# A change to a kernel

A Trainium2 kernel in raw Bass. Each change is traced through the code before it is run; then its result is given, and at the end why.

## The inputs

From the reference program:

~~~python
kernel_name = 'mk_conv_preact_d2_conv_nchw128_r4_cb332c'
~~~

The reference program's inputs, by name, type and shape:

~~~text
x: float32 [1, 32, 56, 56]
L0_conv_b_rel_table: float32 [169, 4]
L0_conv_b_qkv_w: float32 [96, 32]
L0_conv_b_proj_w: float32 [32, 32]
L0_conv_b_proj_b: float32 [32]
L0_conv_b_ln_g: float32 [32]
L0_conv_b_ln_b: float32 [32]
L0_conv_b_fc1_w: float32 [128, 32]
L0_conv_b_fc1_b: float32 [128]
L0_conv_b_fc2_w: float32 [32, 128]
L0_conv_b_fc2_b: float32 [32]
L0_conv_g_rel_table: float32 [3969, 4]
L0_conv_g_qkv_w: float32 [96, 32]
L0_conv_g_proj_w: float32 [32, 32]
L0_conv_g_proj_b: float32 [32]
L0_conv_g_ln_g: float32 [32]
L0_conv_g_ln_b: float32 [32]
L0_conv_g_fc1_w: float32 [128, 32]
L0_conv_g_fc1_b: float32 [128]
L0_conv_g_fc2_w: float32 [32, 128]
L0_conv_g_fc2_b: float32 [32]
L1_conv_W_enc: float32 [32, 256]
L1_conv_b_enc: float32 [256]
L1_conv_log_dt: float32 [256]
L1_conv_A_log_real: float32 [256, 4]
L1_conv_A_imag: float32 [256, 4]
L1_conv_C_real: float32 [256, 4]
L1_conv_C_imag: float32 [256, 4]
L1_conv_D: float32 [256]
L1_conv_W_glu: float32 [256, 512]
L1_conv_b_glu: float32 [512]
L1_conv_ln_gamma: float32 [256]
L1_conv_ln_beta: float32 [256]
L1_conv_W_dec: float32 [256, 32]
L1_conv_b_dec: float32 [32]
~~~

## The kernel

This version passes the check below. Parts that the changes do not touch are left out, as marked.

~~~python
from contextlib import ExitStack
import numpy as np
import concourse.bass as bass
from concourse import mybir
ALU = mybir.AluOpType
ACT = mybir.ActivationFunctionType
AX = mybir.AxisListType
F32 = mybir.dt.float32
F16 = mybir.dt.float16
C = 32
IMG = 56
PX = IMG * IMG
HEADS, HD = 4, 8
E = 128
DM = 256
TAPS = 16
N2 = 4
CW = 448
NCH = PX // CW
TT = 112
TPC = CW // TT
ZH = C + 1
ZC = 2 * ZH + 1
SIDE = {"b": 7, "g": 8}
PI = float(np.pi)
SEGMENTS = ((0, 1), (1, 4), (4, 7))
def columns(names):
    at, where = 0, {}
    for name, width in names:
        where[name] = (at, width)
        at += width
    return where, at
SHAPE_CONSTS = [("ident", 128), ("blockmean", 128), ("mean256", 128), ("center", 128), ("ident_rep", 96),
                ("qlo", 1), ("klo", 1)]
STAGE = [("wq", 128), ("wk", 128), ("wv", 32), ("wp", 32), ("fc1", 128), ("fc2t", 96), ("fc1_b", 1),
# ... lines 36 to 38 left out
CONST_AT, CONST_W = columns(SHAPE_CONSTS)
STAGE_AT, STAGE_W = columns(STAGE)
S4D_AT, S4D_W = columns(S4D)
def vit_s4d_kernel(nc, x, x_win, consts, pick, stage_b, stage_g, s4d, w_glu, tab_b, tab_g, out):
    with ExitStack() as ctx:
        def sb(name, shape, dt=F32):
            return ctx.enter_context(nc.sbuf_tensor(name, shape, dt))
        def sem(name):
            return ctx.enter_context(nc.semaphore(name))
        ps = ctx.enter_context(nc.psum_tensor("ps", [128, 8, 512], F32))
# ... lines 49 to 84 left out
        sq = sb("sq", [128, 448])
        lnv = sb("lnv", [128, 448])
        rstd = sb("rstd", [128, 448])
        eps = sb("eps", [128, 1])
        neghalf = sb("neghalf", [128, 32])
        yn = sb("yn", [128, 448])
        wpr = {k: sb("wpr_" + k, [32, HEADS, 4, HD]) for k in "bg"}
        wpx = {k: sb("wpx_" + k, [128, 2, 32]) for k in "bg"}
        pbc = {k: sb("pbc_" + k, [128, 1]) for k in "bg"}
        im = {k: sb("im_" + k, [128, 96]) for k in "bg"}
        aff = {k: sb("aff_" + k, [128, 96]) for k in "bg"}
        affz = {k: sb("affz_" + k, [128, 2, 96]) for k in "bg"}
        cvec = {k: sb("cvec_" + k, [96, 1]) for k in "bg"}
        center16 = sb("center16", [64, 32], F16)
        x1 = sb("x1", [96, PX])
        stats = sb("stats", [96, 2, NCH, 6])
        mv = sb("mv", [96, 2, 2])
        gr = sb("gr", [96, 2, 2])
        tk = sb("tk", [128, 40, 8])
        vre = sb("vre", [128, TAPS, 8])
        vim = sb("vim", [128, TAPS, 8])
        tmp = sb("tmp", [128, 4, 8, 8])
        arg = sb("arg", [128, 16])
        sc = sb("sc", [128, 16])
        taps = sb("taps", [128, 2, TAPS])
        ksum = sb("ksum", [128, TAPS, 4])
        cum = sb("cum", [128, 2, TAPS])
        edge = sb("edge", [128, 2, TAPS])
        ybias = sb("ybias", [128, 2])
        zero16 = sb("zero16", [128, TAPS])
        gt = sb("gt", [128, 2, TAPS * C])
        gw = sb("gw", [128, 4, 256])
        gw_hi = sb("gw_hi", [128, 4, 256], F16)
        gw_lo = sb("gw_lo", [128, 4, 256], F16)
        PAD = TAPS
        u4hi = sb("u4hi", [128, PAD + PX + 4], F16)
        u4lo = sb("u4lo", [128, PAD + PX + 4], F16)
        gy_hi = (qs, ks)
        ptv = pt
        gy = [[ptv[:, b, 512 * a:512 * a + CW] for a in range(2)] for b in range(2)]
        sg = [ptv[:, 0, 1024 + 512 * a:1024 + 512 * a + CW] for a in range(2)]
        ag = [ptv[:, 1, 1024 + 512 * a:1024 + 512 * a + CW] for a in range(2)]
        prv = pr
        rr = [[prv[:, b, 512 * a:512 * a + CW] for a in range(2)] for b in range(2)]
        prh = prv[:, 2, :].bitcast(F16)
        rr_hi = [[prh[:, 512 * (2 * b + a):512 * (2 * b + a) + CW] for a in range(2)] for b in range(2)]
        rr_lo = [[prh[:, 2048 + 512 * (2 * b + a):2048 + 512 * (2 * b + a) + CW] for a in range(2)] for b in range(2)]
        rsq = [[prv[:, b, 1024 + 512 * a:1024 + 512 * a + CW] for a in range(2)] for b in range(2)]
        vmv = vm_buf[:, :].bitcast(F16)
        gy_lo = [vmv[:, a * PX:(a + 1) * PX] for a in range(2)]
        wdg = sb("wdg", [128, 2, 32])
        wdc = sb("wdc", [128, 2, ZH])
        wdc_hl = sb("wdc_hl", [128, 2, 2 * ZH], F16)
        zs = sb("zs", [TT, 2, TPC, ZH])
        dcst = sb("dcst", [32, 1])
        var1 = sb("var1", [TT, 2, TPC])
        veps1 = sb("veps1", [TT, 2, TPC])
        rs1 = sb("rs1", [TT, 2, TPC])
        zt = sb("zt", [TT, 2, TPC, C])
        osb = u32[0:32, :]
        s_cst, s_pb, s_pg, s_par, s_wg = (sem(n) for n in ("consts_in", "par_b_in", "par_g_in", "s4d_in", "wglu_in"))
        s_x = [sem(f"x_half{i}_in") for i in range(2)]
        s_tab = {k: sem("bias_in_" + k) for k in "bg"}
        s_btz = sem("bias_zeroed")
        s_bt = {k: sem("bias_split_" + k) for k in "bg"}
        s_prep = sem("weights_prepared_dve")
        s_ws = {k: sem("qkv_split_" + k) for k in "bg"}
        s_fold = {k: sem("fold_mm_" + k) for k in "bg"}
        s_affz = {k: sem("ff_weights_by_strip_" + k) for k in "bg"}
        s_folded = {k: sem("folded_" + k) for k in "bg"}
        s_gn = sem("group_norm_dve")
        s_uhi = {k: sem("u_hi_" + k) for k in "bgs"}
        s_ulo = {k: sem("u_lo_" + k) for k in "bgs"}
        s_ulop = {k: sem("u_lo_by_pool_" + k) for k in "bg"}
        s_qk = {k: sem("qk_mm_" + k) for k in "bg"}
        s_qkhi = {k: sem("qk_hi_" + k) for k in "bg"}
        s_qks = {k: sem("qk_split_" + k) for k in "bg"}
        s_v = {k: sem("v_mm_" + k) for k in "bg"}
        s_vm = {k: sem("v_out_" + k) for k in "bg"}
        s_p1 = {k: sem("scores_mm_" + k) for k in "bg"}
        s_mx = {k: sem("row_max_" + k) for k in "bg"}
        s_mxt = {k: sem("row_max_turned_" + k) for k in "bg"}
        s_mxe = {k: sem("row_max_spread_" + k) for k in "bg"}
        s_p2 = {k: sem("turned_scores_mm_" + k) for k in "bg"}
        s_exp = {k: sem("exp_" + k) for k in "bg"}
        s_pv = {k: sem("pv_mm_" + k) for k in "bg"}
        s_ln = {k: sem("row_sum_log_" + k) for k in "bg"}
        s_rec = {k: sem("row_inverse_" + k) for k in "bg"}
        s_wpr = sem("proj_spread")
        s_const = sem("attention_constants")
        s_rstd = {k: sem("ln_rstd_" + k) for k in "bg"}
        s_img = {k: sem("image_order_" + k) for k in "bg"}
        s_on = {k: sem("attention_out_" + k) for k in "bg"}
        s_pj = {k: sem("proj_mm_" + k) for k in "bg"}
        s_sq = {k: sem("ln_square_" + k) for k in "bg"}
        s_var = {k: sem("ln_var_mm_" + k) for k in "bg"}
        s_lnv = {k: sem("ln_var_log_" + k) for k in "bg"}
        s_yn = {k: sem("ln_out_" + k) for k in "bg"}
        s_ff = {k: sem("ff_mm_" + k) for k in "bg"}
        s_x1 = sem("x1_ready")
        s_act = sem("tap_act")
        s_pool = sem("tap_pool")
        s_tapin = sem("tap_reciprocal")
        s_angles = sem("tap_angles")
        s_abs = sem("tap_abs")
        s_gnr = sem("group_norm_rstd")
        s_rs1 = sem("s4d_ln_power")
        s_neg = sem("minus_half_ready")
        s_sel = sem("sel_in")
        s_xr = sem("x_image_in")
        s_ffo = sem("stage_b_out")
        s_vmz = sem("values_zeroed")
        s_mxz = sem("row_max_zeroed")
        s_eps = sem("eps_ready")
        s_fill = sem("fill_ready")
        s_u32 = sem("u_float32")
        s_u32b = sem("u_float32_by_act")
        s_taps = sem("taps_ready")
        s_gt = sem("tap_weights_t")
        s_gtm = sem("tap_weights_mm")
        s_gwc = sem("tap_weights_copied")
        s_gws = sem("tap_weights_split")
        s_wgs = sem("wglu_split")
        s_we = sem("wenc_split")
        s_edge = sem("edge_terms")
        s_wd = sem("dec_scaled")
        s_wdm = sem("dec_fold_mm")
        s_wdc = sem("dec_centered")
        s_padz = sem("pad_zeroed")
        s_shhi = [sem(f"shifted_hi_in{i}") for i in range(len(SEGMENTS))]
        s_shlo = [sem(f"shifted_lo_in{i}") for i in range(len(SEGMENTS))]
        s_shpool = [sem(f"shifted_lo_by_pool_in{i}") for i in range(len(SEGMENTS))]
        s_first = sem("first_shifted_hi")
        s_cv = sem("conv_mm")
        s_cve = sem("conv_edge_added")
        s_g32 = sem("gelu_f32")
        s_ghi = sem("gelu_hi")
        s_glo = sem("gelu_lo")
        s_gg = sem("glu_gate_mm")
        s_ga = sem("glu_value_mm")
        s_gh = sem("enc_mm")
        s_sg = sem("sigmoid")
        s_ag = sem("gated")
        s_r = sem("residual_sum")
        s_rhi = sem("residual_hi")
        s_rlo = sem("residual_lo_by_dve")
        s_rlop = sem("residual_lo_by_pool")
        s_rq = sem("residual_square")
        s_r2 = sem("residual_square_sum")
        s_z = sem("dec_mm")
        s_m2 = sem("mean_square_copied")
        s_t1 = sem("token_stats")
        s_zt = sem("dec_scaled_rows")
        s_zb = sem("dec_back_mm")
        s_o = sem("out_ready")
        s_out = sem("out_stored")
        def const(name, rows=128):
            a, w = CONST_AT[name]
            return cst[0:rows, a:a + w]
        def weight(k, name, rows=128, first=0):
            a, w = STAGE_AT[name]
            return par[k][first:rows, a:a + w]
        def s4(name, rows=128):
            a, w = S4D_AT[name]
            return p1[0:rows, a:a + w]
        def geometry(k):
            s = SIDE[k]
            n = IMG // s
            return s, s * s, n, s * IMG
        strips = {"b": [[(0, 0, 8), (1, 0, 8)], [(2, 0, 8), (3, 0, 8)], [(4, 0, 8), (5, 0, 8)],
                        [(6, 0, 4), (6, 4, 4)], [(7, 0, 4), (7, 4, 4)]],
                  "g": [[(0, 0, 7), (1, 0, 7)], [(2, 0, 7), (3, 0, 7)], [(4, 0, 7), (5, 0, 7)],
                        [(6, 0, 4), (6, 4, 3)]]}
        groups = {k: len(strips[k]) for k in "bg"}
        def rows_of(k, g):
            return sorted({r for r, _, _ in strips[k][g]})
        def wide(k, g):
            return strips[k][g][0][2]
        def group_of(k, r):
            return next(g for g in range(groups[k]) if r in rows_of(k, g))
        def ln_rows(k, g):
            first = 64 * (g % 2)
            return slice(first, first + 64)
        def halves_of(k, g):
            return ((0, 4), (4, wide(k, g))) if wide(k, g) > 4 else ((0, wide(k, g)),)
        def halves_done(k, g):
            return sum(len(halves_of(k, i)) for i in range(g + 1))
        def half_index(k, g, half):
            return halves_done(k, g - 1) + half
        def tiles_for(k, g):
            return 2 * rows_of(k, g)[-1] + 2
        def rows_done(k, g):
            return rows_of(k, g)[-1] + 1
        def ring_uses(k):
            uses = [("v", 0)]
            for g in range(groups[k]):
                if g >= 1:
                    uses += [("n", g - 1)] + [("f", r) for r in rows_of(k, g - 1)]
                if g < groups[k] - 1:
                    uses.append(("v", g + 1))
            uses += [("n", groups[k] - 1)] + [("f", r) for r in rows_of(k, groups[k] - 1)]
            return uses
        ring = {k: {u: i for i, u in enumerate(ring_uses(k))} for k in "bg"}
        def ring_bank(k, use):
            return ps[:, 4 + ring[k][use] % 2, :]
        def qk_bank(k, i):
            return ps[:, 4 + i % 4 if i < 8 else i % 2, :]
        def decoded(n):
            bank = 6 if n < NCH - 1 else GATE[0]
            return ps[0:TT, bank, 0:TPC * ZC].rearrange("p (t c) -> p t c", c=ZC)
        GATE, VALUE, ENC = (4, 0), (5, 1), (2, 3)
        def squares(n):
            return decoded(n)[:, :, 2 * ZH] if n < NCH - 1 else ps[0:TT, VALUE[0], 0:TPC]
        BACK = 7
        def ff_done_sem(k):
            return s_ffo if k == "b" else s_x1
        def wait_ring_free(eng, k, use):
            i = ring[k][use] - 2
            if i < 0:
                eng.wait_ge(s_qks[k], 7 + i)
                return
            kind, n = ring_uses(k)[i]
            eng.wait_ge({"v": s_vm[k], "n": s_lnv[k], "f": ff_done_sem(k)}[kind], n + 1)
        block = ctx.enter_context(nc.Block())
        @block.sync
        def _(sp):
            for half in range(2):
                c = slice(half * PX // 2, (half + 1) * PX // 2)
                for i in range(2):
                    sp.dma_start(x1[32 * i:32 * i + 32, c], x_win[:, c]).then_inc(s_x[half], 16)
            sp.dma_start(sel[:, :], pick).then_inc(s_sel, 16)
            for k, tab in (("b", tab_b), ("g", tab_g)):
                s, T, n, cw = geometry(k)
                if k == "g":
                    sp.wait_ge(s_bt["b"], 2)
                for y in range(s):
                    sp.dma_start(bias32[y * s:(y + 1) * s, :, 0:T],
                                 tab[:, :, (s - 1 - y) * s:(s - 1 - y) * s + T]).then_inc(s_tab[k], 16)
            for i in range(3):
                sp.dma_start(xr[32 * i:32 * i + 32, :], x).then_inc(s_xr, 16)
            sp.wait_ge(s_padz, 1)
            for seg, (first, last) in enumerate(SEGMENTS):
                sp.wait_ge(s_uhi["s"], last)
                for s in range(0 if seg else 2, 4):
                    sp.dma_start(u4hi[32 * s:32 * s + 32, PAD + s + first * CW:PAD + s + last * CW],
                                 ust["s"][0:32, first * CW:last * CW]).then_inc(s_shhi[seg], 16)
                sp.wait_ge(s_ulo["s"], last)
                for s in range(2, 4):
                    sp.dma_start(u4lo[32 * s:32 * s + 32, PAD + s + first * CW:PAD + s + last * CW],
                                 ust["s"][32:64, first * CW:last * CW]).then_inc(s_shlo[seg], 16)
            for n in range(NCH):
                sp.wait_ge(s_o, n + 1)
                sp.dma_start(out[:, n * CW:(n + 1) * CW], osb[:, n * CW:(n + 1) * CW]).then_inc(s_out, 16)
            sp.wait_ge(s_out, 16 * NCH)
        @block.gpsimd
        def _(pool):
            steps = [0]
            def step(ins):
                steps[0] += 1
                ins.then_inc(s_pool, 1)
                pool.wait_ge(s_pool, steps[0])
            pool.dma_start(p1[:, :], s4d).then_inc(s_par, 16)
            pool.dma_start(par["g"][:, :], stage_g).then_inc(s_pg, 16)
            nc.gpsimd.memset(bt["b"][:, :, :], 0.0)
            nc.gpsimd.memset(bt["g"][:, :, :], 0.0).then_inc(s_btz, 1)
            nc.gpsimd.memset(neghalf[:, :], -0.5).then_inc(s_neg, 1)
            nc.gpsimd.memset(ust["b"][:, PX:PX + 16], 0.0)
            nc.gpsimd.memset(eps[:, :], 1e-5).then_inc(s_eps, 1)
            nc.gpsimd.memset(mx[:, :, :], 0.0).then_inc(s_mxz, 1)
            nc.gpsimd.memset(vm_buf[:, 0:2048], 0.0).then_inc(s_vmz, 1)
            nc.gpsimd.memset(u4hi[:, 0:PAD + 4], 0.0)
            nc.gpsimd.memset(u4lo[:, 0:PAD + 4], 0.0).then_inc(s_padz, 1)
            pool.wait_ge(s_padz, 1)
            def term(i):
                return tk[:, i, :]
            def mul(o, a, b):
                step(nc.gpsimd.tensor_tensor(o, a, b, ALU.mult))
            def add(o, a, b, op=ALU.add):
                step(nc.gpsimd.tensor_tensor(o, a, b, op))
            def ts(o, a, s1, s2=None, op0=ALU.mult, op1=None):
                if s2 is None:
                    step(nc.gpsimd.tensor_scalar(o, a, s1, None, op0))
                else:
                    step(nc.gpsimd.tensor_scalar(o, a, s1, s2, op0, op1))
            def pair(a):
                return a.rearrange("p (a n) -> p a n", a=2)
            dt_b = tk[:, 0, 0:2].unsqueeze(2).broadcast_to([128, 2, N2])
            pool.wait_ge(s_par, 16)
            pool.wait_ge(s_act, 2)
            mul(pair(term(3)), pair(s4("a_imag")), dt_b)
            ts(arg[:, 0:8], term(3), 0.5)
            ts(arg[:, 8:16], term(3), 0.5, PI / 2, ALU.mult, ALU.add)
            turns = tk[:, 8:10, :].rearrange("p a n -> p (a n)")
            part = tk[:, 10:12, :].rearrange("p a n -> p (a n)")
            MAGIC = float(3 << 22)
            ts(turns, arg[:, :], 1.0 / (2 * PI))
            ts(turns, turns, MAGIC, None, ALU.add)
            ts(turns, turns, MAGIC, None, ALU.subtract)
            ts(part, turns, 6.28125)
            add(arg[:, :], arg[:, :], part, ALU.subtract)
            ts(part, turns, 2 * PI - 6.28125)
            add(arg[:, :], arg[:, :], part, ALU.subtract)
            nc.gpsimd.tensor_scalar(arg[:, :], arg[:, :], 3.1415925, -3.1415925, ALU.min,
                                    ALU.max).then_inc(s_angles, 1)
            pool.wait_ge(s_gn, 3)
            nc.gpsimd.tensor_tensor(gr[:, 0, 0:1], mv[:, 0, 1:2], neghalf[0:96, 0:1], ALU.pow).then_inc(s_gnr, 1)
            pool.wait_ge(s_gnr, 1)
            mul(pair(term(2)), pair(term(1)), dt_b)
            ts(term(2), term(2), -1.0)
            mul(term(19), term(1), term(1))
            mul(term(20), s4("a_imag"), s4("a_imag"))
            nc.gpsimd.tensor_tensor(term(19), term(19), term(20), ALU.add).then_inc(s_abs, 1)
            ts(term(4), term(2), 1.0 / 64, -0.5, ALU.mult, ALU.max)
            ts(term(5), term(4), 1.0 / 7, 1.0, ALU.mult, ALU.add)
            for j in range(6, 1, -1):
                mul(term(5), term(5), term(4))
                ts(term(5), term(5), 1.0 / j, 1.0, ALU.mult, ALU.add)
            mul(term(5), term(5), term(4))
            for _ in range(6):
                ts(term(6), term(5), 2.0, None, ALU.add)
                mul(term(5), term(5), term(6))
            def tap_terms():
                pool.wait_ge(s_act, 3)
                sh, ch = sc[:, 0:8], sc[:, 8:16]
                mul(term(13), sh, sh)
                ts(term(13), term(13), 2.0)
                mul(term(14), sh, ch)
                ts(term(14), term(14), 2.0)
                ts(term(15), term(13), -1.0, 1.0, ALU.mult, ALU.add)
                mul(term(16), term(5), term(15))
                add(term(16), term(16), term(13), ALU.subtract)
                ts(term(17), term(5), 1.0, None, ALU.add)
                mul(term(17), term(17), term(14))
                ts(term(18), term(16), 1.0, None, ALU.add)
                mul(term(22), term(17), s4("a_imag"))
                mul(term(23), term(16), term(1))
                add(term(22), term(22), term(23), ALU.subtract)
                mul(term(23), term(17), term(1))
                mul(term(24), term(16), s4("a_imag"))
                add(term(23), term(23), term(24))
                ts(term(23), term(23), -1.0)
# ... lines 426 to 441 left out
                    def spread(a):
                        return a.unsqueeze(1).broadcast_to([128, t, 8])
# ... lines 444 to 475 left out
            def glu_weights():
                pool.wait_ge(s_wg, 16)
                nc.gpsimd.tensor_copy(wglu_hi[:, :, :], wglu[:, :, :]).then_inc(s_wgs, 1)
                pool.wait_ge(s_wgs, 1)
                nc.gpsimd.tensor_tensor(wglu_lo[:, :, :], wglu[:, :, :], wglu_hi[:, :, :],
                                        ALU.subtract).then_inc(s_wgs, 1)
            def dec_weights():
                for a in range(2):
                    ins = nc.gpsimd.tensor_scalar(wdg[:, a, :], s4("wdec")[:, a * C:(a + 1) * C],
                                                  s4("gamma")[:, a:a + 1], None, ALU.mult)
                ins.then_inc(s_wd, 1)
            pool.dma_start(wglu[:, :, :], w_glu).then_inc(s_wg, 16)
            def window_lo(n):
                c = slice(n * 784, (n + 1) * 784)
                pool.wait_ge(s_u32b, n)
                pool.wait_ge(s_uhi["b"], n + 1)
                nc.gpsimd.tensor_tensor(ust["b"][32:64, c], u32[32:64, c], ust["b"][32:64, c],
                                        ALU.subtract).then_inc(s_ulop["b"], 1)
                pool.wait_ge(s_ulop["b"], n - 1)
            def grid_lo(r):
                src = x1[32:64, r * CW:(r + 1) * CW].rearrange("p (y j x) -> p j y x", y=8, x=8)
                dst = ust["g"][32:64, r * CW:(r + 1) * CW].rearrange("p (j y x) -> p j y x", y=8, x=8)
                pool.wait_ge(s_uhi["g"], r + 1)
                nc.gpsimd.tensor_tensor(dst, src, dst, ALU.subtract).then_inc(s_ulop["g"], 1)
                pool.wait_ge(s_ulop["g"], r - 2)
# ... lines 501 to 517 left out
            def residual_lo(n):
                pool.wait_ge(s_rhi, 2 * n + 1)
                if n >= 2:
                    pool.wait_ge(s_z, n - 1)
                nc.gpsimd.tensor_tensor(rr_lo[n % 2][0], rr[n % 2][0], rr_hi[n % 2][0],
                                        ALU.subtract).then_inc(s_rlop, 1)
            def add_squares(n):
                pool.wait_ge(s_rq, 2 * n + 2)
                nc.gpsimd.tensor_tensor(rsq[n % 2][0], rsq[n % 2][0], rsq[n % 2][1], ALU.add).then_inc(s_r2, 1)
            def token_power(n):
                pool.wait_ge(s_t1, 4 * n + 4)
                if n >= 2:
                    pool.wait_ge(s_zt, n - 1)
                nc.gpsimd.tensor_tensor(rs1[:, n % 2, :], veps1[:, n % 2, :], neghalf[0:TT, 0:TPC],
                                        ALU.pow).then_inc(s_rs1, 1)
# ... lines 533 to 541 left out
        def _(act):
# ... lines 543 to 555 left out
            def window_hi(n):
                c = slice(n * 784, (n + 1) * 784)
                nc.scalar.activation(ust["b"][:, c], x1[:, c], ACT.Identity, bias=gr[:, 0, 1:2],
                                     scale=gr[:, 0, 0:1]).then_inc(s_uhi["b"], 1)
            def window_f32(n):
                c = slice(n * 784, (n + 1) * 784)
                nc.scalar.activation(u32[32:64, c], x1[32:64, c], ACT.Identity, bias=gr[32:64, 0, 1:2],
                                     scale=gr[32:64, 0, 0:1]).then_inc(s_u32b, 1)
            def qk_hi(k, i):
                cw = geometry(k)[3]
                act.wait_ge(s_qk[k], i + 1)
                if i >= 4:
                    act.wait_ge(s_qks[k], i - 3)
                nc.scalar.copy(q_hi[:, i % 4, 0:cw], qk_bank(k, i)[:, 0:cw]).then_inc(s_qkhi[k], 1)
# ... lines 570 to 583 left out
            def exp(k, g, hp):
                cw = wide(k, g) * geometry(k)[1]
                act.wait_ge(s_p2[k], 2 * g + hp + 1)
                if g >= 3:
                    act.wait_ge(s_pv[k], halves_done(k, g - 3))
                elif k == "g":
                    act.wait_ge(s_pv["b"], halves_done("b", groups["b"] - 1))
                dst = pr[:, g % 3, 1024 * hp:1024 * hp + 1024].rearrange("p (h c) -> p h c", h=2)
                nc.scalar.activation(dst[:, :, 0:cw], ps[:, 2:4, 0:cw], ACT.Exp).then_inc(s_exp[k], 1)
            def row_inverse(k, g, half):
                T = geometry(k)[1]
# ... lines 595 to 627 left out
            def block_out(g):
                cw = geometry("b")[3]
                for r in rows_of("b", g):
                    act.wait_ge(s_ff["b"], r + 1)
                    if r == 0:
                        act.wait_ge(s_ulop["b"], 2)
                    nc.scalar.activation(u32[:, r * cw:(r + 1) * cw], ring_bank("b", ("f", r))[0:96, 0:cw],
                                         ACT.Identity, bias=cvec["b"][:, :]).then_inc(s_ffo, 1)
            def grid_hi(r):
                act.wait_ge(s_img["b"], 5)
                src = x1[:, r * CW:(r + 1) * CW].rearrange("p (y j x) -> p j y x", y=8, x=8)
                dst = ust["g"][:, r * CW:(r + 1) * CW].rearrange("p (j y x) -> p j y x", y=8, x=8)
                nc.scalar.copy(dst, src).then_inc(s_uhi["g"], 1)
# ... lines 641 to 742 left out
        def _(dve):
            def group_norm(j, first):
                dve.wait_ge(s_gn, first)
                nc.vector.bn_aggr(mv[:, j, :], stats[:, j, :, :].rearrange("p n s -> p (n s)")).then_inc(s_gn, 1)
                dve.wait_ge(s_gn, first + 1)
                nc.vector.tensor_scalar(mv[:, j, 1:2], mv[:, j, 1:2], 1e-5, None, ALU.add).then_inc(s_gn, 1)
                if j == 0:
                    head_constants()
                dve.wait_ge(s_gnr, j + 1)
                nc.vector.tensor_scalar(gr[:, j, 1:2], mv[:, j, 0:1], gr[:, j, 0:1], -1.0, ALU.mult,
                                        ALU.mult).then_inc(s_gn, 1)
                dve.wait_ge(s_gn, first + 3)
# ... lines 755 to 765 left out
            def split_bias(k):
                T = geometry(k)[1]
# ... lines 768 to 787 left out
            def fold_by_strip(k):
                dve.wait_ge(s_folded[k], 2)
                for w2 in range(2):
                    ins = nc.vector.tensor_scalar(affz[k][:, w2, :], aff[k][:, :], half_of[:, w2:w2 + 1], None,
                                                  ALU.mult)
                ins.then_inc(s_affz[k], 1)
            def fold_constant(k):
                dve.wait_ge(s_fold[k], 2)
                nc.vector.tensor_tensor(cvec[k][:, :], ps[0:96, 0, 256:257], weight(k, "fc2_b", 96),
                                        ALU.add).then_inc(s_folded[k], 1)
            def split_lo(k, c, n):
                j = 0 if k == "b" else 1
                if k == "b":
                    dve.wait_ge(*(s_u32b, n) if n else (s_u32, 1))
                else:
                    nc.vector.tensor_scalar(u32[32:64, c], x1[32:64, c], gr[32:64, j, 0:1], gr[32:64, j, 1:2],
                                            ALU.mult, ALU.add).then_inc(s_u32, 1)
                    dve.wait_ge(s_u32, n + 2)
                dve.wait_ge(s_uhi[k], n + 1)
                nc.vector.tensor_tensor(ust[k][32:64, c], u32[32:64, c], ust[k][32:64, c],
                                        ALU.subtract).then_inc(s_ulo[k], 1)
            def qk_split(k, i):
                cw = geometry(k)[3]
                dve.wait_ge(s_qkhi[k], i + 1)
                dst, low = (qs, "qlo") if i % 2 == 0 else (ks, "klo")
                r = i // 2
                nc.vector.scalar_tensor_tensor(out=dst[:, r * cw:(r + 1) * cw], in0=q_hi[:, i % 4, 0:cw],
                                               scalar=const(low), in1=qk_bank(k, i)[:, 0:cw], op0=ALU.mult,
                                               op1=ALU.add).then_inc(s_qks[k], 1)
            def head_constants():
                dve.wait_ge(s_cst, 16)
                nc.vector.tensor_reduce(head_of[:, :], const("ident_rep")[:, 0:32].rearrange("p (h j) -> p h j", j=8),
                                        AX.X, ALU.add).then_inc(s_const, 1)
                dve.wait_ge(s_const, 1)
            def attention_constants():
                ident = const("ident")
                nc.vector.tensor_reduce(col_of[:, :], const("ident_rep")[:, 0:32].rearrange("p (h j) -> p j h", j=8),
                                        AX.X, ALU.add)
                nc.vector.tensor_reduce(quad_of[:, :], ident.rearrange("p (b l) -> p b l", l=32), AX.X, ALU.add)
                halves = ident.rearrange("p (w m) -> p w m", w=2)
                for i, k in enumerate("bg"):
                    ins = nc.vector.tensor_reduce(key_of[:, i, :], halves[:, :, 0:geometry(k)[1]], AX.X, ALU.add)
                ins.then_inc(s_const, 1)
# ... lines 831 to 845 left out
            def row_max(k, g, hp):
                T, n = geometry(k)[1], wide(k, g)
                dve.wait_ge(s_p1[k], 2 * g + hp + 1)
                if k == "b" and g == 0 and hp == 0:
                    dve.wait_ge(s_mxz, 1)
                m = mx[:, g % 2, 16 * hp:16 * hp + 16].rearrange("p (h j) -> p h j", h=2)
                nc.vector.tensor_reduce(m[:, :, 0:n], ps[:, 0:2, 0:n * T].rearrange("p h (j m) -> p h j m", m=T),
                                        AX.X, ALU.max).then_inc(s_mx[k], 1)
# ... lines 854 to 866 left out
            def attention_out(k, g, half):
                T = geometry(k)[1]
# ... lines 869 to 872 left out
                if g >= 2:
                    dve.wait_ge(s_pj[k], g - 1)
                elif k == "g":
                    dve.wait_ge(s_pj["b"], groups["b"])
                nc.vector.tensor_tensor(on[:, g % 2, first * T:last * T], ps[:, 6, 0:w], rec[:, u % 2, 0:w],
                                        ALU.mult).then_inc(s_on[k], 1)
            def layer_norm(k, g):
                cw = wide(k, g) * geometry(k)[1]
                rows = ln_rows(k, g)
                dve.wait_ge(s_rstd[k], g + 1)
                if g >= 2:
                    dve.wait_ge(s_ff[k], rows_done(k, g - 2))
                elif k == "g":
                    dve.wait_ge(s_ff["b"], 8)
                nc.vector.scalar_tensor_tensor(out=yn[rows, 0:cw], in0=ps[rows, 7, 0:cw], scalar=pbc[k][rows, :],
                                               in1=rstd[rows, 0:cw], op0=ALU.add, op1=ALU.mult).then_inc(s_yn[k], 1)
            def residual(r):
                cw = geometry("g")[3]
                c = slice(r * cw, (r + 1) * cw)
                dve.wait_ge(s_ff["g"], r + 1)
                dve.wait_ge(s_xr, 48)
                nc.vector.scalar_tensor_tensor(out=u32[:, c], in0=ring_bank("g", ("f", r))[0:96, 0:cw],
                                               scalar=cvec["g"][:, :], in1=xr[:, c], op0=ALU.add,
                                               op1=ALU.add).then_inc(s_x1, 1)
            def to_image(k, first, last):
                nc.vector.transpose(x1[:, :].rearrange("p (c k) -> p k c", c=C)[:, first:last, :],
                                    u32[:, first * C:last * C].rearrange("p (k c) -> p k c", c=C)
                                    ).then_inc(s_img[k], 1)
            def block_to_image(first, last):
                cw = geometry("b")[3]
                dve.wait_ge(s_ffo, last)
                to_image("b", first * cw // C, last * cw // C)
            def image_row(r):
                dve.wait_ge(s_x1, r + 1)
                if r == 0:
                    dve.wait_ge(s_ulop["g"], 4)
                to_image("g", 14 * r, 14 * (r + 1))
                dve.wait_ge(s_img["g"], r + 1)
                ins = nc.vector.bn_stats(stats[:, 1, r, :], x1[:, :].rearrange("p (c k) -> p c k", c=C)
                                         [:, :, 14 * r:14 * (r + 1)])
                if r == NCH - 1:
                    ins.then_inc(s_gn, 1)
            def grid_lo(r):
                src = x1[32:64, r * CW:(r + 1) * CW].rearrange("p (y j x) -> p j y x", y=8, x=8)
                dst = ust["g"][32:64, r * CW:(r + 1) * CW].rearrange("p (j y x) -> p j y x", y=8, x=8)
                dve.wait_ge(s_uhi["g"], r + 1)
                nc.vector.tensor_tensor(dst, src, dst, ALU.subtract).then_inc(s_ulo["g"], 1)
            def window_f32(n):
                c = slice(n * 784, (n + 1) * 784)
                nc.vector.tensor_scalar(u32[32:64, c], x1[32:64, c], gr[32:64, 0, 0:1], gr[32:64, 0, 1:2],
                                        ALU.mult, ALU.add).then_inc(s_u32, 1)
            def window_lo(n):
                split_lo("b", slice(n * 784, (n + 1) * 784), n)
            def tap_sums():
                dve.wait_ge(s_gt, 2)
                nc.vector.memset(zero16[:, :], 0.0).then_inc(s_edge, 1)
                dve.wait_ge(s_edge, 1)
                for a in range(2):
                    ins = nc.vector.tensor_tensor_scan(cum[:, a, :], taps[:, a, :], zero16[:, :], 0.0,
                                                       ALU.add, ALU.add)
                ins.then_inc(s_edge, 1)
                dve.wait_ge(s_edge, 2)
                for a in range(2):
                    nc.vector.tensor_scalar(edge[:, a, :], cum[:, a, :], cum[:, a, TAPS - 1:TAPS],
                                            s4("benc")[:, a:a + 1], ALU.subtract, ALU.mult)
                    ins = nc.vector.tensor_tensor(ybias[:, a:a + 1], cum[:, a, TAPS - 1:TAPS],
                                                  s4("benc")[:, a:a + 1], ALU.mult)
                ins.then_inc(s_edge, 1)
            def tap_split():
                for a in range(2):
                    dve.wait_ge(s_gwc, a + 1)
                    nc.vector.tensor_tensor(gw_lo[:, :, a * 128:(a + 1) * 128],
                                            ps[:, a, :].rearrange("p (j d) -> p j d", j=4),
                                            gw_hi[:, :, a * 128:(a + 1) * 128], ALU.subtract).then_inc(s_gws, 1)
            def dec_weights():
                dve.wait_ge(s_wdm, 1)
                for a in range(2):
                    nc.vector.tensor_tensor(wdc[:, a, 0:C], wdg[:, a, :], ps[:, 6, 0:C], ALU.subtract)
                    nc.vector.tensor_copy(wdc[:, a, C:C + 1], const("mean256")[:, 0:1])
                nc.vector.tensor_tensor(dcst[:, :], ps[0:32, 6, 64:65], s4("b_dec", 32),
                                        ALU.add).then_inc(s_wdc, 1)
                dve.wait_ge(s_wdc, 1)
                nc.vector.tensor_copy(wdc_hl[:, :, 0:ZH], wdc[:, :, :]).then_inc(s_wdc, 1)
                dve.wait_ge(s_wdc, 2)
                nc.vector.tensor_tensor(wdc_hl[:, :, ZH:2 * ZH], wdc[:, :, :], wdc_hl[:, :, 0:ZH],
                                        ALU.subtract).then_inc(s_wdc, 1)
            nc.vector.memset(fill[:, :], 0.0).then_inc(s_fill, 1)
            split_weights("b")
            for n in range(NCH):
                dve.wait_ge(s_x[(n + 1) * CW > PX // 2], 48)
                ins = nc.vector.bn_stats(stats[:, 0, n, :], x1[:, n * CW:(n + 1) * CW])
            ins.then_inc(s_gn, 1)
            dve.wait_ge(s_cst, 16)
            nc.vector.tensor_copy(center16[0:32, :], const("center", 32)[:, 0:32])
            nc.vector.tensor_copy(center16[32:64, :], const("center", 32)[:, 0:32]).then_inc(s_prep, 1)
            group_norm(0, 1)
            for k in "bg":
                n = geometry(k)[2]
                if k == "b":
                    window_f32(0)
                    fold("b")
                    window_lo(0)
                    fold_constant("b")
                    attention_constants()
                    split_bias("b")
                else:
                    for r in range(3):
                        grid_lo(r)
                for i in range(4):
                    qk_split(k, i)
                if k == "b":
                    attention_tiles()
                row_max(k, 0, 0)
                if k == "b":
                    window_lo(1)
                row_max(k, 0, 1)
                spread_max(k, 0)
                for i in range(4, 8):
                    qk_split(k, i)
                if k == "b":
                    dve.wait_ge(s_abs, 1)
                    nc.vector.reciprocal(tk[:, 21, :], tk[:, 19, :]).then_inc(s_tapin, 1)
                last = groups[k] - 1
                for g in range(groups[k]):
                    if g < last:
                        row_max(k, g + 1, 0)
                        row_max(k, g + 1, 1)
                    if g >= 1:
                        layer_norm(k, g - 1)
                    attention_out(k, g, 0)
                    if g < last:
                        spread_max(k, g + 1)
                    for i in (8 + 4 * g, 9 + 4 * g):
                        if i < 2 * n:
                            qk_split(k, i)
                    if k == "g" and g >= 1:
                        residual(rows_of("g", g - 1)[0])
                    if len(halves_of(k, g)) > 1:
                        attention_out(k, g, 1)
                    for i in (10 + 4 * g, 11 + 4 * g):
                        if i < 2 * n:
                            qk_split(k, i)
                    if k == "b":
                        if g == 0:
                            split_bias("g")
                            split_weights("g")
                        if g == last - 1:
                            fold("g")
                            fold_by_strip("g")
                        if g == 1:
                            fold_by_strip("b")
                        if g == last:
                            fold_constant("g")
                        if g >= 1:
                            block_to_image(rows_of("b", g - 1)[0], rows_done("b", g - 1))
                    else:
                        if g >= 1:
                            first, second = rows_of("g", g - 1)
                            image_row(first)
                            residual(second)
                            image_row(second)
                        if g == 1:
                            tap_sums()
                        if g == last - 1:
                            tap_split()
                layer_norm(k, last)
                if k == "g":
                    residual(6)
                    image_row(6)
                else:
                    block_to_image(7, 8)
            group_norm(1, 5)
            for n in range(NCH):
                split_lo("s", slice(n * CW, (n + 1) * CW), n)
            for n in range(NCH):
                for a in range(2):
                    i = 2 * n + a
                    if n == 0:
                        dve.wait_ge(s_cv, i + 1)
                        dve.wait_ge(s_edge, 3)
                        nc.vector.tensor_tensor(ps[:, i % 4, 0:TAPS], ps[:, i % 4, 0:TAPS], edge[:, a, :],
                                                ALU.add).then_inc(s_cve, 1)
                if n == 0:
                    dec_weights()
                for a in range(2):
                    i = 2 * n + a
                    dve.wait_ge(s_ghi, i + 1)
                    nc.vector.tensor_tensor(gy_lo[a][:, n * CW:(n + 1) * CW], gy[n % 2][a],
                                            gy_hi[a][:, n * CW:(n + 1) * CW], ALU.subtract).then_inc(s_glo, 1)
            def token_stats(n):
                z = decoded(n)
                v, e = (a[:, n % 2, :] for a in (var1, veps1))
                m = zs[:, n % 2, :, C]
                dve.wait_ge(s_z, n + 1)
                nc.vector.tensor_copy(zs[:, n % 2, :, :], z[:, :, 0:ZH]).then_inc(s_t1, 1)
                dve.wait_ge(s_t1, 4 * n + 1)
                nc.vector.tensor_tensor(zs[:, n % 2, :, :], z[:, :, ZH:2 * ZH], zs[:, n % 2, :, :],
                                        ALU.add).then_inc(s_t1, 1)
                dve.wait_ge(s_t1, 4 * n + 2)
                nc.vector.tensor_tensor(v, m, m, ALU.mult).then_inc(s_t1, 1)
                dve.wait_ge(s_t1, 4 * n + 3)
                nc.vector.scalar_tensor_tensor(out=e, in0=squares(n), scalar=1e-5, in1=v, op0=ALU.add,
                                               op1=ALU.subtract).then_inc(s_t1, 1)
            def token_scale(n):
                dve.wait_ge(s_rs1, n + 1)
                if n >= 2:
                    dve.wait_ge(s_zb, n - 1)
                nc.vector.tensor_tensor(zt[:, n % 2, :, :], zs[:, n % 2, :, 0:C],
                                        rs1[:, n % 2, :].unsqueeze(2).broadcast_to([TT, TPC, C]),
                                        ALU.mult).then_inc(s_zt, 1)
            def output(n):
                c = slice(n * CW, (n + 1) * CW)
                dve.wait_ge(s_zb, n + 1)
                nc.vector.scalar_tensor_tensor(out=osb[:, c], in0=ps[0:32, BACK, 0:CW], scalar=dcst[:, :],
                                               in1=x1[0:32, c], op0=ALU.add, op1=ALU.add).then_inc(s_o, 1)
            def gated_residual(n, a):
                i = 2 * n + a
                dve.wait_ge(s_ga, i + 1)
                dve.wait_ge(s_sg, i + 1)
                nc.vector.scalar_tensor_tensor(out=ag[a], in0=ps[:, VALUE[a], 0:CW],
                                               scalar=s4("bglu")[:, a:a + 1], in1=sg[a], op0=ALU.add,
                                               op1=ALU.mult).then_inc(s_ag, 1)
                dve.wait_ge(s_ag, i + 1)
                dve.wait_ge(s_gh, i + 1)
                if n >= 2:
                    dve.wait_ge(s_z, n - 1)
                nc.vector.scalar_tensor_tensor(out=rr[n % 2][a], in0=ps[:, ENC[a], 0:CW],
                                               scalar=s4("benc")[:, a:a + 1], in1=ag[a], op0=ALU.add,
                                               op1=ALU.add).then_inc(s_r, 1)
            def residual_lo(n):
                dve.wait_ge(s_rhi, 2 * n + 2)
                nc.vector.tensor_tensor(rr_lo[n % 2][1], rr[n % 2][1], rr_hi[n % 2][1],
                                        ALU.subtract).then_inc(s_rlo, 1)
            last = NCH - 1
            for n in range(NCH):
                gated_residual(n, 0)
                if n >= 2:
                    output(n - 2)
                if 1 <= n < last:
                    token_stats(n - 1)
                gated_residual(n, 1)
                if 1 <= n < last:
                    token_scale(n - 1)
                residual_lo(n)
            token_stats(last - 1)
            token_stats(last)
            token_scale(last - 1)
            output(last - 1)
            token_scale(last)
            output(last)
        @block.tensor
        def _(pe):
            def fold(k):
                pe.wait_ge(s_cst, 16)
                pe.wait_ge(s_pb if k == "b" else s_pg, 16)
                bank = ps[:, 0, :]
                pe.wait_ge(s_wpr, 1 + "bg".index(k))
                nc.tensor.matmul(bank[:, 0:32], wpr[k][:, :, :, :].rearrange("p h r d -> p (h r d)"),
                                 const("center", 32)[:, 0:32], start=True, stop=True)
                nc.tensor.matmul(bank[:, 32:33], const("center", 32), weight(k, "proj_b", 32),
                                 start=True, stop=True)
                nc.tensor.matmul(bank[:, 64:160], weight(k, "fc1"), weight(k, "fc2t"), start=True,
                                 stop=True).then_inc(s_fold[k], 1)
            def fold_constant(k):
                pe.wait_ge(s_folded[k], 1)
                bank = ps[:, 0, :]
                nc.tensor.matmul(bank[0:96, 256:257], weight(k, "fc2t"), weight(k, "fc1_b"), start=True, stop=False)
                nc.tensor.matmul(bank[0:96, 256:257], im[k][0:32, :], weight(k, "ln_b", 32), start=False,
                                 stop=True).then_inc(s_fold[k], 1)
            def qk(k, i):
                cw = geometry(k)[3]
                r, a = i // 2, i % 2
                if i >= 8 and i % 4 < 2:
                    pe.wait_ge(s_mx[k], min(i // 2, 8))
                elif i >= 8:
                    pe.wait_ge(s_qks[k], i - 1)
                elif i >= 4:
                    pe.wait_ge(s_qks[k], i - 3)
                elif i == 0 and k == "g":
                    pe.wait_ge(s_ffo, 8)
                elif i == 2 and k == "g":
                    pe.wait_ge(s_on["b"], halves_done("b", groups["b"] - 1))
                elif i == 3 and k == "g":
                    pe.wait_ge(s_yn["b"], groups["b"])
                if a == 0:
                    if k == "b":
                        pe.wait_ge(*(s_ulo["b"], r // 2 + 1) if r < 4 else (s_ulop["b"], r // 2 - 1))
                    else:
                        pe.wait_ge(*(s_ulo["g"], r + 1) if r < 3 else (s_ulop["g"], r - 2))
                nc.tensor.matmul(qk_bank(k, i)[:, 0:cw], wst[k][:, a * 128:(a + 1) * 128],
                                 ust[k][:, r * cw:(r + 1) * cw], start=True, stop=True).then_inc(s_qk[k], 1)
            def values(k, g):
                s, T, n, cw = geometry(k)
                wait_ring_free(pe, k, ("v", g))
                bank = ring_bank(k, ("v", g))
                for j in range(wide(k, g)):
                    for w2, (r, j0, nj) in enumerate(strips[k][g]):
                        if j >= nj:
                            continue
                        at = (r * n + j0 + j) * T
                        ins = nc.tensor.matmul(bank[64 * w2:64 * w2 + T, j * C:(j + 1) * C], ust[k][:, at:at + T],
                                               wst[k][:, 256:288], start=True, stop=True)
                ins.then_inc(s_v[k], 1)
            def scores(k, g, hp):
                s, T, n, cw = geometry(k)
                u = 2 * g + hp
                if u:
                    pe.wait_ge(s_mx[k], u)
                else:
                    pe.wait_ge(s_folded[k], 3)
                    pe.wait_ge(s_sel, 16)
                    pe.wait_ge(s_bt[k], 2)
                nw = wide(k, g)
                if g >= 2:
                    pe.wait_ge(s_qks[k], min(4 * g + 4, 2 * n))
                for hh in range(2):
                    h = 2 * hp + hh
                    nc.tensor.matmul(ps[:, hh, 0:nw * T].rearrange("p (w m) -> p w m", m=T), sel[:, :],
                                     bt[k][:, h, 0:1, 0:T].broadcast_to([128, nw, T]), start=True, stop=True)
                pe.wait_ge(s_qks[k], tiles_for(k, g))
                for j in range(nw):
                    for i in range(2):
                        for w2, (r, j0, nj) in enumerate(strips[k][g]):
                            if j >= nj:
                                continue
                            hh = (i + w2) % 2
                            h = 2 * hp + hh
                            hr = slice(32 * h, 32 * h + 32)
                            win = slice((r * n + j0 + j) * T, (r * n + j0 + j + 1) * T)
                            ins = nc.tensor.matmul(ps[64 * w2:64 * w2 + T, hh, j * T:(j + 1) * T],
                                                   qs[hr, win], ks[hr, win],
                                                   start=False, stop=True, skip_group_check=True)
                ins.then_inc(s_p1[k], 1)
            def turned_scores(k, g, hp):
                s, T, n, cw = geometry(k)
                u = 2 * g + hp
                if u:
                    pe.wait_ge(s_exp[k], u)
                elif k == "g":
                    pe.wait_ge(s_exp["b"], 2 * groups["b"])
                nw = wide(k, g)
# ... lines 1214 to 1280 left out
            def variance(k, g):
                cw = wide(k, g) * geometry(k)[1]
                rows = ln_rows(k, g)
                wait_ring_free(pe, k, ("n", g))
                pe.wait_ge(s_sq[k], g + 1)
                nc.tensor.matmul(ring_bank(k, ("n", g))[rows, 0:cw], const("blockmean")[rows, rows],
                                 sq[rows, 0:cw], start=True, stop=True).then_inc(s_var[k], 1)
# ... lines 1288 to 1306 left out
            def keep_running(count):
                for _ in range(count):
                    nc.tensor.matmul(ps[:, 3, :], fill[:, 0:128], fill[:, :], start=True, stop=True)
            def tap_weights():
                pe.wait_ge(s_gt, 2)
                for a in range(2):
                    for j in range(4):
                        ins = nc.tensor.transpose(ps[:, a, j * 128:(j + 1) * 128],
                                                  gt[:, a, j * 128:(j + 1) * 128], const("ident"))
                    ins.then_inc(s_gtm, 1)
            def decoder_weights():
                pe.wait_ge(s_wd, 1)
                for a in range(2):
                    nc.tensor.matmul(ps[:, 6, 0:C], const("mean256"), wdg[:, a, :], start=(a == 0),
                                     stop=(a == 1))
                for a in range(2):
                    ins = nc.tensor.matmul(ps[0:32, 6, 64:65], s4("wdec")[:, a * C:(a + 1) * C],
                                           s4("beta")[:, a:a + 1], start=(a == 0), stop=(a == 1))
                ins.then_inc(s_wdm, 1)
# ... lines 1326 to 1328 left out
            for k in "bg":
# ... lines 1330 to 1342 left out
                for g in range(groups[k]):
# ... lines 1344 to 1357 left out
                    if g >= 1:
                        for r in rows_of(k, g - 1):
                            feed_forward(k, r)
                    if g == last - 1:
# ... lines 1362 to 1377 left out
                if k == "g":
                    decoder_weights()
                for r in rows_of(k, last):
                    feed_forward(k, r)
            pe.wait_ge(s_gws, 2)
# ... lines 1383 to 1420 left out
            def mean_square(n, a):
                for q in range(TPC):
                    tok = slice(q * TT, (q + 1) * TT)
                    ins = nc.tensor.matmul(squares(n)[:, q:q + 1], rsq[n % 2][a][:, tok], const("mean256")[:, 0:1],
                                           start=(n < last or (a == 0 and q == 0)), stop=(n < last or a == 1),
                                           skip_group_check=True)
                return ins
# ... lines 1428 to 1451 left out
            def decoded_back(n):
                pe.wait_ge(s_zt, n + 1)
                if n >= 1:
                    pe.wait_ge(s_o, n)
                for q in range(TPC):
                    ins = nc.tensor.transpose(ps[0:32, BACK, q * TT:(q + 1) * TT], zt[:, n % 2, q, :],
                                              const("ident", TT)[:, 0:TT])
                ins.then_inc(s_zb, 1)
            def gate(n, a):
                if n >= 1:
                    pe.wait_ge(s_sg, 2 * n + a - 1)
                elif a == 1:
                    pe.wait_ge(s_ghi, 2 * NCH - 1)
                glu(n, 1, a, GATE[a], s_gg)
# ... lines 1466 to 1492 left out
def _stack(parts, rows=128):
    total = sum(a.shape[1] for a in parts)
    whole = np.zeros((rows, total), np.float32)
    at = 0
    for a in parts:
        whole[:a.shape[0], at:at + a.shape[1]] = a
        at += a.shape[1]
    return whole
def _shape_constants():
    ident = np.eye(128, dtype=np.float32)
    block = np.kron(np.eye(4), np.full((32, 32), 1 / 32)).astype(np.float32)
    center = np.tile((np.eye(32) - 1 / 32).astype(np.float32), (1, 4))
    rows = np.arange(128)
    low = [np.where(rows % 32 // HD == r, -1.0, 0.0).astype(np.float32)[:, None] for r in (2, 1)]
    return _stack([ident, block, np.full((128, 128), 1 / 256, np.float32), center,
                   np.tile(ident[:32, :32], (4, 3)), *low])
def _pick():
    n = np.arange(128)
    return (n[:, None] % 64 == n[None, :] % 64).astype(np.float16)
def _stage(qkv_w, proj_w, proj_b, ln_g, ln_b, fc1_w, fc1_b, fc2_w, fc2_b):
    qkv = qkv_w.reshape(3, HEADS, HD, C)
    def spread(w):
        out = np.zeros((C, HEADS, 4, HD), np.float32)
        out[:, :, 0:3, :] = w.transpose(2, 0, 1)[:, :, None, :]
        return np.tile(out.reshape(C, 128), (3, 1))
    return _stack([spread(qkv[0]), spread(qkv[1]), np.tile(qkv[2].reshape(C, C).T, (3, 1)), proj_w,
                   np.tile(fc1_w, (1, 4)), np.tile(fc2_w.T, (1, 3)), fc1_b[:, None],
                   np.tile(fc2_b[:, None], (3, 1)), proj_b[:, None], np.tile(ln_g[:, None], (4, 1)),
                   ln_b[:, None]])
def _halves(a):
    a = a.reshape(2, 128, -1)
    return a.transpose(1, 0, 2).reshape(128, -1)
def _table(t, side):
    w = 2 * side - 1
    t = t[:w * w].reshape(w, w, HEADS)[::-1, ::-1].transpose(2, 0, 1)
    return np.stack([t[:, :, side - 1 - x:2 * side - 1 - x] for x in range(side)]).reshape(side, HEADS, w * side)
def kernel(x, **p):
# ... lines 1530 to 1534 left out
    arrays = {
# ... lines 1536 to 1541 left out
        "s4d": _stack([np.tile(l1["W_enc"], (3, 1)), _halves(l1["W_enc"].T), _halves(l1["W_dec"]),
# ... lines 1543 to 1552 left out
    args = [nc.dram_tensor(k, v.shape, mybir.dt.from_np(v.dtype), kind="ExternalInput").ap()
            for k, v in arrays.items()]
    out = nc.dram_tensor("out", (C, PX), F32, kind="ExternalOutput").ap()
# ... lines 1556 to 1559 left out
~~~

## The check

Each version is built for the chip and then run in the instruction-level simulator with its race detector on. The run must end, and the outputs must be finite and agree with the reference within bounds. A version can fail by a data race, a semaphore race, a deadlock, NaN or inf, wrong values, a read of memory that it has not written, or a refusal by the build. The simulator fills memory that was never written with NaN and refuses most reads of bytes that still belong to an earlier tile.

## Change 1, to the kernel above

~~~diff
--- before.py
+++ after.py
@@ -252,7 +252,7 @@
             n = IMG // s
             return s, s * s, n, s * IMG
         strips = {"b": [[(0, 0, 8), (1, 0, 8)], [(2, 0, 8), (3, 0, 8)], [(4, 0, 8), (5, 0, 8)],
-                        [(6, 0, 4), (6, 4, 4)], [(7, 0, 4), (7, 4, 4)]],
+                        [(6, 0, 8), (7, 0, 8)]],
                   "g": [[(0, 0, 7), (1, 0, 7)], [(2, 0, 7), (3, 0, 7)], [(4, 0, 7), (5, 0, 7)],
                         [(6, 0, 4), (6, 4, 3)]]}
         groups = {k: len(strips[k]) for k in "bg"}
~~~

### Trace

1. The diff has one hunk. In `strips["b"]` the two last groups, `[(6, 0, 4), (6, 4, 4)]` and `[(7, 0, 4), (7, 4, 4)]`, become one group `[(6, 0, 8), (7, 0, 8)]`. This changes `groups["b"]` from 5 to 4, `wide("b", 3)` from 4 to 8, `ring`, `halves_of`, `tiles_for`, `rows_done`, and the counts of all per-group semaphores for "b". PSUM banks 0 to 7, `mx`, `pr` and `yn` are touched through these helpers.

2. Shapes. For "b", `geometry` gives s=7, T=49, n=8, cw=392. Group 3 then has the same shape as group 0: `cw = wide(k, g) * geometry(k)[1]` = 392 fp32 columns, 1568 bytes, inside a 2 KiB bank. The `values` output takes 8*32 = 256 columns, at partitions 0 to 48 and 64 to 112. `row_max` writes `m[:, :, 0:8]` in a 16-wide half. The Trainium skill's PSUM page limits one matmul output to one bank, and these fit.

3. Does group 3 ask for q/k tiles before they exist? `tiles_for("b", 3)` = 2*7+2 = 16, formerly 14. The DVE splits tiles 0 to 7 before the loop, 8 to 11 at g=0 and 12 to 15 at g=1. `row_max("b", 3, 0)` comes at g=2, when `s_qks["b"]` can already be 16. For g=2, `tiles_for` is 12, reached at the end of trip 0, and its `row_max` is in trip 1. That order is free of a cycle on the DVE side.

4. Does `qk` wait for too many maxima? `pe.wait_ge(s_mx[k], min(i // 2, 8))` needs 4 at i=8 and 6 at i=12 and 13. The new total is 2*4 = 8, and 6 arrive with `row_max("b", 2, 1)` in trip 1, ahead of the split of tile 12. This closes. The PE's placement of these calls lies in omitted lines.

5. Do the waits naming the last group follow? `exp` for "g" uses `halves_done("b", groups["b"] - 1)`, now 8 halves (2 each), formerly 2+2+2+1+1 = 8. `attention_out` uses `groups["b"]`, and `qk` uses `s_yn["b"]` with `groups["b"]`, both 4. `layer_norm` for "g" waits for `s_ff["b"]` at 8, and rows still number 8. These counts follow the table.

6. The DVE's "b" trips, with last = 3. `if g >= 1: block_to_image(rows_of("b", g - 1)[0], rows_done("b", g - 1))` gives:
 - g=1: (0, 2); g=2: (2, 4); g=3: (4, 6).
 - after the loop: `block_to_image(7, 8)`, with literal bounds.
 Before the change there was also g=4 with (6, 7). Is row 6 now covered? No: the four calls cover rows 0 to 5 and row 7 only, so row 6 of the block result never reaches `x1`.

7. How many increments does `s_img["b"]` receive? Each `to_image` does `.then_inc(s_img[k], 1)` once. The passing code makes 4 in the loop and 1 after it, 5 in all. Now there are 3 and 1, so 4. The printed callers of `to_image("b", ...)` are only in `block_to_image`.

8. Who waits for it? `grid_hi` in the ScalarE block starts with `act.wait_ge(s_img["b"], 5)`. With 4 as the final value this never passes. `grid_hi` alone, among the printed lines, posts `s_uhi["g"]`.

9. What follows? DVE starts "g" with `grid_lo(r)` and `dve.wait_ge(s_uhi["g"], r + 1)`, which hangs at r=0. GpSimd's `grid_lo` waits on the same semaphore. PE's `qk("g", 0)` needs `s_ulo["g"]` at 1, so it cannot run either. Nothing among these can add the fifth increment. The stage "g" output, `s_x1` and `s_o` are never reached, and SP waits on `s_o`.

10. Could something fail earlier? `attend`, `turned_scores`, `feed_forward`, `spread_max`, `project` and the ScalarE schedule are partly left out, so their handling of a two-row last group is unseen. The printed ring waits and buffer-reuse waits are computed from `groups`, and group 3 repeats the geometry of groups 0 to 2. `fold("g")` moves to trip 2 on DVE through `g == last - 1`; its PE counterpart is under the same printed test.

11. Ranking. The missing fifth `s_img["b"]` increment stops the run on every schedule. The untransposed row 6 would give wrong values, but it lies behind that wait. A race in the unseen group handling is only possible. The forecast is a hang at `act.wait_ge(s_img["b"], 5)`.

Verdict before the run: it deadlocks (chance of passing: 2 in 100).

### Result

The version deadlocked.

~~~text
DeadlockException: Deadlock detected!
simulate(): machine quiescent with 25 timeline(s) still parked — deadlock:
  core 0 I-1163: parked on SemWait { wait: SyncWait { sync_type: semaphore, id: 123, ant_name: Some("u_hi_g"), wait_mode: sem_ge_imm, wait_value: Some(1), wait_reg: None }, receive_overhead_ns: 7 }
  core 0 I-2589: parked on SemWait { wait: SyncWait { sync_type: semaphore, id: 123, ant_name: Some("u_hi_g"), wait_mode: sem_ge_imm, wait_value: Some(1), wait_reg: None }, receive_overhead_ns: 12 }
  core 0 I-357: parked on SemWait { wait: SyncWait { sync_type: semaphore, id: 123, ant_name: Some("u_hi_g"), wait_mode: sem_ge_imm, wait_value: Some(4), wait_reg: None }, receive_overhead_ns: 35 }
[cut]
~~~

## Trying a fix

Steps 6 to 9 found this fault. The cut message shows three waits on `u_hi_g`: two for 1, one of them as in `grid_lo(0)`, and one for 4, as in `grid_lo(3)`. Its poster sits behind `s_img["b"]` at 5; the missing row 6 call supplies both count and data.

~~~diff
--- before.py
+++ after.py
@@ -1041,4 +1041,5 @@
                     image_row(6)
                 else:
+                    block_to_image(6, 7)
                     block_to_image(7, 8)
             group_norm(1, 5)
~~~

Three calls in the loop and two after it give `s_img["b"]` its five increments, and they cover rows 0 to 7. The added call waits for `s_ffo` at 7, which the last group's feed-forward supplies without needing this transpose. The stage "g" tail still holds only row 6 and needs no change. The remaining risk is a left-out schedule line that assumes five "b" groups, or the earlier `fold("g")` meeting a reader of bank 0. A pass is likely. Chance of passing: 82 in 100.

The patched version passed the check.

The pass confirms five increments and all eight rows moved; it was not run on a chip. It also shows in the simulator that the left-out schedule takes four "b" groups. The patch cures the fault and keeps the merged group. It gives up nothing of the change. Its bounds 6, 7 and 8 stay literal, so another table would need a recount. `block_to_image(6, 8)` with a wait for 4 in `grid_hi` is another place to mend, not run; it rests on no left-out line waiting for `s_img["b"]` at 5.

## Why change 1 failed

A wait for at least a count passes only when the increments posted add up to that count, whatever the trip count of the loop that posts them.

In the original kernel the group holding row 7 alone made the fixed bounds right: the trip g = 4 moved row 6, then `block_to_image(7, 8)` moved row 7. By the code a chip would hang as well, since no printed instruction supplies the fifth increment (not run).

The trace in hindsight. The trace's forecast was right, and steps 6 to 8 decided it. The recounts hold: 16 tiles for group 3, six maxima at tiles 12 and 13, eight halves before and after.

Step 9 is false in "SP waits on `s_o`": SP's code comes first to `sp.wait_ge(s_uhi["s"], last)`, whose poster is left out, and then to `sp.wait_ge(s_ulo["s"], last)`, which only the later `split_lo("s", ...)` could satisfy among printed lines, so it never gets to `s_o`.

Step 10's "its PE counterpart is under the same printed test" rests on left-out lines: the body under PE's `if g == last - 1:` is not shown. Its "computed from `groups`" is too broad: some printed reuse waits hold a literal, such as `dve.wait_ge(s_ff["b"], 8)` in `layer_norm`, which counts the 8 rows and so stays right. The pass of the patched version settles step 10's doubts about the merged group in the simulator.

To carry over. When a change merges or splits entries of a table that sets loop trips, recount every increment made per trip against waits with a literal value, and check that calls with literal bounds after the loop still cover what the loop leaves.
